# Two-layer group-normalized image self-attention with decomposed relative position biases

A Trainium2 kernel in Tile, and a series of changes to it. Each change is traced through the code, then its result is given.

The kernel runs eight (layer, image) steps of six head pairs each, with eight query tiles of 128 per pair. In each unit PE issues the scores of the next tile, VectorE adds the position terms and takes the row maximum, ScalarE exponentiates, and GpSimd normalizes and prepares the position sums two units ahead. `turn` transposes the weights in 32 by 32 blocks and moves them by DMA into `pt`, which `weigh` multiplies with the transposed V once per four tiles. Projections for the next pair and output projections of the previous image are generators that `take` advances a few matmuls per unit. PE keeps the written order under `manual_schedule`, and all other ordering comes from tracked tile dependencies and the slots of each tag.

## The inputs

The reference program's inputs, by name, type and shape:

~~~text
x: float32 [4, 32, 32, 768]
L0_conv_Wqkv: float32 [768, 2304]
L0_conv_Wproj: float32 [768, 768]
L0_conv_bproj: float32 [768]
L0_conv_rel_pos_h: float32 [63, 64]
L0_conv_rel_pos_w: float32 [63, 64]
L1_conv_qkv_w: float32 [2304, 768]
L1_conv_qkv_b: float32 [2304]
L1_conv_proj_w: float32 [768, 768]
L1_conv_proj_b: float32 [768]
L1_conv_rel_pos_h: float32 [27, 64]
L1_conv_rel_pos_w: float32 [27, 64]
~~~

## The kernel

This version passes the check below.

~~~python
from contextlib import ExitStack
import concourse.bass as bass
import concourse.tile as tile
from concourse import mybir
from concourse._compat import with_exitstack
from concourse.masks import make_identity
FP = mybir.dt.float32
AF = mybir.ActivationFunctionType
ALU = mybir.AluOpType
P = 128
B, HW, C = 4, 32, 768
S = HW * HW
NH, D = 12, 64
NC = C // P
NT = S // P
NG, GS = 32, C // 32
EPS = 1e-5
SCALE = D ** -0.5
HALF = 512
LAYERS = 2
NP = NH // 2
FULL = 2 * HW - 1
BIG = 3.0e38
@with_exitstack
def attention_blocks(ctx: ExitStack, tc: tile.TileContext, a: dict, out: bass.AP):
    nc = tc.nc
    PSUM = bass.MemoryType.PSUM
    const = ctx.enter_context(tc.tile_pool(name="const", bufs=1))
    wpool = ctx.enter_context(tc.tile_pool(name="weights", bufs=4))
    wopool = ctx.enter_context(tc.tile_pool(name="wo", bufs=2))
    xpool = ctx.enter_context(tc.tile_pool(name="x", bufs=7))
    apool = ctx.enter_context(tc.tile_pool(name="attn", bufs=7))
    qkpool = ctx.enter_context(tc.tile_pool(name="qk", bufs=2))
    vpool = ctx.enter_context(tc.tile_pool(name="v", bufs=2))
    scpool = ctx.enter_context(tc.tile_pool(name="sc", bufs=6))
    tbpool = ctx.enter_context(tc.tile_pool(name="tb", bufs=4))
    ptpool = ctx.enter_context(tc.tile_pool(name="pt", bufs=1))
    relpool = ctx.enter_context(tc.tile_pool(name="rel", bufs=2))
    iopool = ctx.enter_context(tc.tile_pool(name="io", bufs=2))
    small = ctx.enter_context(tc.tile_pool(name="small", bufs=4))
    dram = ctx.enter_context(tc.tile_pool(name="scratch", bufs=1, space=bass.MemoryType.DRAM))
    dram2 = ctx.enter_context(tc.tile_pool(name="scratch2", bufs=2, space=bass.MemoryType.DRAM))
    ps_s = ctx.enter_context(tc.tile_pool(name="ps_s", bufs=3, space=PSUM))
    ps_m = ctx.enter_context(tc.tile_pool(name="ps_m", bufs=2, space=PSUM))
    mid = [dram.tile([C, S], FP, tag=f"mid{b}", name=f"mid{b}") for b in range(B)]
    srcs = [[a["x"][b] for b in range(B)], mid]
    dsts = [mid, [out[b] for b in range(B)]]
    images = [(l, b) for l in range(LAYERS) for b in range(B)]
    NI = len(images)
    NPAIR = NI * NP
    xn_of, w_of, wo_of = {}, {}, {}
    def load_x(im):
        l, b = images[im]
        xn_of[im] = [xpool.tile([P, S], FP, tag="xn", name=f"xn_{im}_{c}") for c in range(NC)]
        for c in range(NC):
            nc.sync.dma_start(out=xn_of[im][c], in_=srcs[l][b][c * P : (c + 1) * P, :])
    def load_w(g):
        im, pair = divmod(g, NP)
        src = a[f"wqkv{images[im][0]}"][pair].rearrange("k p (c o) -> k p c o", c=NC)
        for which in range(3):
            w = wpool.tile([P, NC, P], FP, tag="w", name=f"w_{g}_{which}")
            w_of[g, which] = w
            nc.sync.dma_start(out=w, in_=src[which])
    load_x(0)
    load_w(0)
    ident = const.tile([P, P], FP, tag="ident", name="ident")
    make_identity(nc, ident)
    grp = const.tile([P, NC, NG], FP, tag="grp", name="grp")
    nc.gpsimd.memset(grp, 1.0 / GS)
    grpT = const.tile([NG, C], FP, tag="grpT", name="grpT")
    nc.gpsimd.memset(grpT, 1.0)
    for sign, base in ((1, 0), (-1, GS - 1)):
        nc.gpsimd.affine_select(
            out=grp, in_=grp, compare_op=ALU.is_ge, fill=0.0, base=base,
            pattern=[[sign * P, NC], [-sign * GS, NG]], channel_multiplier=sign,
        )
        nc.gpsimd.affine_select(
            out=grpT, in_=grpT, compare_op=ALU.is_ge, fill=0.0, base=base,
            pattern=[[sign, C]], channel_multiplier=-sign * GS,
        )
    tabs = []
    for l in range(LAYERS):
        tab = const.tile([P, 2, 2 * HW], FP, tag=f"tab{l}", name=f"tab{l}")
        nc.gpsimd.memset(tab, 0.0)
        for i, ax in enumerate("hw"):
            src = a[f"rel{ax}{l}"]
            n = src.shape[1]
            nc.sync.dma_start(out=tab[:, i, FULL - n : FULL], in_=src)
            if n < FULL:
                nc.gpsimd.tensor_copy(
                    tab[:, i, : FULL - n],
                    tab[:, i, FULL - n : FULL - n + 1].to_broadcast([P, FULL - n]),
                )
        nc.gpsimd.tensor_scalar(tab, tab, 1.0 / SCALE, None, ALU.mult)
        tabs.append(tab.rearrange("p a r -> p (a r)"))
    bo = []
    for l in range(LAYERS):
        t = const.tile([P, NC], FP, tag=f"bo{l}", name=f"bo{l}")
        nc.sync.dma_start(out=t, in_=a[f"bo{l}"])
        bo.append(t)
    bqkv = const.tile([P, 3, NP], FP, tag="bqkv", name="bqkv")
    nc.sync.dma_start(out=bqkv, in_=a["bqkv1"].rearrange("p (k n) -> p k n", k=3))
    nc.gpsimd.tensor_scalar(bqkv[:, 0, :], bqkv[:, 0, :], SCALE * SCALE, None, ALU.mult)
    mv_of = {}
    def norm_stats(im):
        xn = xn_of[im]
        mv = small.tile([P, NC, 2], FP, tag="mv", name=f"mv_{im}")
        mv_of[im] = mv
        for c in range(NC):
            st = small.tile([P, 2, 6], FP, tag="st", name=f"st_{im}_{c}")
            for i in range(2):
                nc.vector.bn_stats(st[:, i, :], xn[c][:, i * HALF : (i + 1) * HALF])
            nc.vector.bn_aggr(mv[:, c, :], st.rearrange("p i s -> p (i s)"))
    def group_mean(cols, name):
        t = ps_m.tile([P, HALF], FP, tag="m", name=f"gm_{name}")
        for c in range(NC):
            nc.tensor.matmul(
                t[0:NG, 0:1], lhsT=grp[:, c, :], rhs=cols(c), start=(c == 0), stop=(c == NC - 1)
            )
        return t[0:NG, 0:1]
    def to_channels(g, name):
        t = ps_m.tile([P, HALF], FP, tag="m", name=f"gb_{name}")
        for c in range(NC):
            nc.tensor.matmul(
                t[:, c : c + 1], lhsT=grpT[:, c * P : (c + 1) * P], rhs=g, start=True, stop=True
            )
        return t[:, 0:NC]
    def norm_apply(im):
        xn, mv, n = xn_of[im], mv_of[im], f"{im}"
        g = small.tile([NG, 4], FP, tag="g", name=f"g_{n}")
        mean = small.tile([P, NC], FP, tag="mean", name=f"mean_{n}")
        rstd = small.tile([P, NC], FP, tag="rstd", name=f"rstd_{n}")
        var = small.tile([P, NC], FP, tag="var", name=f"var_{n}")
        nc.vector.tensor_copy(g[:, 0:1], group_mean(lambda c: mv[:, c, 0:1], f"mean_{n}"))
        nc.vector.tensor_copy(mean, to_channels(g[:, 0:1], f"mean_{n}"))
        nc.vector.tensor_tensor(var, mv[:, :, 0], mean, ALU.subtract)
        nc.vector.tensor_tensor(var, var, var, ALU.mult)
        nc.vector.tensor_tensor(var, var, mv[:, :, 1], ALU.add)
        nc.vector.tensor_scalar(
            g[:, 1:2], group_mean(lambda c: var[:, c : c + 1], f"var_{n}"), EPS, None, ALU.add
        )
        nc.scalar.activation(g[:, 2:3], g[:, 1:2], AF.Sqrt)
        nc.vector.reciprocal(g[:, 3:4], g[:, 2:3])
        nc.vector.tensor_copy(rstd, to_channels(g[:, 3:4], f"rstd_{n}"))
        for c in range(NC):
            nc.vector.tensor_scalar(
                xn[c], xn[c], mean[:, c : c + 1], rstd[:, c : c + 1],
                ALU.subtract, ALU.mult,
            )
    qkv_of, v_of, rel_of, t_of = {}, {}, {}, {}
    def project_in(g, which, i):
        im, pair = divmod(g, NP)
        l = images[im][0]
        xn, w = xn_of[im], w_of[g, which]
        cols = slice(i * HALF, (i + 1) * HALF)
        if i == 0:
            pool, tag = (scpool, "sc") if which == 2 else (qkpool, "qk"[which])
            qkv_of[g, which] = pool.tile([P, S], FP, tag=tag, name=f"{'qkv'[which]}_{g}")
        to = qkv_of[g, which]
        t = ps_m.tile([P, HALF], FP, tag="m", name=f"pj_{g}_{which}_{i}")
        for c in range(NC):
            nc.tensor.matmul(
                t, lhsT=w[:, c, :], rhs=xn[c][:, cols],
                start=(c == 0), stop=(c == NC - 1),
            )
            if c < NC - 1:
                yield True
        bias = bqkv[:, which, pair : pair + 1]
        if which == 0:
            if l == 0:
                nc.scalar.activation(to[:, cols], t, AF.Copy, scale=SCALE)
            else:
                nc.scalar.activation(to[:, cols], t, AF.Identity, bias=bias, scale=SCALE * SCALE)
        elif l == 0:
            nc.vector.tensor_copy(to[:, cols], t)
        else:
            nc.vector.tensor_scalar(to[:, cols], t, bias, None, ALU.add)
        if which == 0:
            early.append(lambda: positions(g, i))
        if which == 2:
            late.append(lambda: turn_values(g, i))
        yield True
    def turn_values(g, i):
        if i == 0:
            v_of[g] = vpool.tile([P, NT, P], FP, tag="v", name=f"v_{g}")
        t = ps_m.tile([P, 4, P], FP, tag="m", name=f"vt_{g}_{i}")
        for j in range(4):
            at = 4 * i + j
            nc.tensor.transpose(t[:, j, :], qkv_of[g, 2][:, at * P : (at + 1) * P], ident)
        nc.scalar.copy(v_of[g][:, 4 * i : 4 * i + 4, :], t)
    def positions(g, i):
        l = images[g // NP][0]
        q = qkv_of[g, 0]
        if i == 0:
            t_of[g] = dram2.tile([2, S, P], FP, tag="tdr", name=f"tdr_{g}")
            rel_of[g] = relpool.tile([P, 2, 2, NT, HW], FP, tag="rel", name=f"rel_{g}")
        ps = ps_s.tile([P, 2, 4, P], FP, tag="s", name=f"tp_{g}_{i}")
        for j in range(4):
            for h in range(2):
                rows = slice(h * D, (h + 1) * D)
                at = 4 * i + j
                nc.tensor.matmul(
                    ps[:, h, j, :], lhsT=q[rows, at * P : (at + 1) * P], rhs=tabs[l][rows, :],
                    start=True, stop=True,
                )
        t = scpool.tile([P, 2, 4, P], FP, tag="sc", name=f"t_{g}_{i}")
        nc.scalar.copy(t, ps)
        td = t_of[g]
        for h in range(2):
            nc.sync.dma_start(
                out=td[h, i * HALF : (i + 1) * HALF, :].rearrange("(j p) r -> p j r", p=P),
                in_=t[:, h, :, :],
            )
        if i == 1:
            for h in range(2):
                for ax in range(2):
                    for y in range(4):
                        row = 32 * y * P + HW - 1 + 2 * HW * ax - (y if ax == 0 else 0)
                        src = bass.AP(
                            td.tensor, td[h].offset + row,
                            [[P - ax, HW], [4 * HW * P - (4 if ax == 0 else 0), NT], [1, HW]],
                        )
                        nc.sync.dma_start(out=rel_of[g][32 * y : 32 * y + 32, h, ax, :, :], in_=src)
    sc_of, tb_of, pt_of, attn_of = {}, {}, {}, {}
    def biases(g, n):
        rel = rel_of[g]
        for h in range(2):
            sc = scpool.tile([P, HW, HW], FP, tag="sc", name=f"sc_{g}_{n}_{h}")
            sc_of[g, n, h] = sc
            nc.gpsimd.tensor_tensor(
                sc, rel[:, h, 0, n, :].unsqueeze(2).to_broadcast([P, HW, HW]),
                rel[:, h, 1, n, :].unsqueeze(1).to_broadcast([P, HW, HW]), ALU.add,
            )
    def scores(g, n):
        q, k = qkv_of[g, 0], qkv_of[g, 1]
        ps = [ps_s.tile([P, S], FP, tag="s", name=f"s_{g}_{n}_{h}") for h in range(2)]
        for i in range(2):
            cols = slice(i * HALF, (i + 1) * HALF)
            for h in range(2):
                rows = slice(h * D, (h + 1) * D)
                nc.tensor.matmul(
                    ps[h][:, cols], lhsT=q[rows, n * P : (n + 1) * P], rhs=k[rows, cols],
                    start=True, stop=True,
                )
        st = small.tile([P, 3, 2], FP, tag="sm", name=f"sm_{g}_{n}")
        for h in range(2):
            sc = sc_of[g, n, h].rearrange("p y x -> p (y x)")
            nc.vector.tensor_tensor_reduce(
                out=sc, in0=ps[h], in1=sc, scale=-1.0, scalar=BIG, op0=ALU.add, op1=ALU.min,
                accum_out=st[:, 0, h : h + 1],
            )
            nc.scalar.activation(
                sc, sc, AF.Exp, bias=st[:, 0, h : h + 1], scale=-1.0,
                accum_out=st[:, 1, h : h + 1],
            )
        nc.vector.reciprocal(st[:, 2, :], st[:, 1, :])
        for h in range(2):
            sc = sc_of[g, n, h].rearrange("p y x -> p (y x)")
            nc.gpsimd.tensor_scalar(sc, sc, st[:, 2, h : h + 1], 1.0, ALU.mult, ALU.mult)
    def turn(g, n):
        half, quarter, j = n // 4, n // 2 % 2, n % 2
        for h in range(2):
            if n % 4 == 0:
                pt_of[g, half, h] = ptpool.tile(
                    [P, NT, 2, 4, 2 * HW], FP, tag=f"pt{h}", name=f"pt_{g}_{half}_{h}"
                )
            if j == 0:
                tb_of[h] = tbpool.tile([P, HW, 2, HW], FP, tag="tb", name=f"tb_{g}_{n}_{h}")
            tb, pt = tb_of[h], pt_of[g, half, h]
            nc.vector.transpose(tb[:, :, j, :], sc_of[g, n, h])
            if j == 1:
                for y in range(4):
                    for r in range(4):
                        nc.sync.dma_start(
                            out=pt[32 * y : 32 * y + 32, :, quarter, r, :],
                            in_=tb[32 * r : 32 * r + 32, y::4, :, :].rearrange("p k n i -> p k (n i)"),
                        )
    def weigh(g, half):
        if half == 0:
            attn_of[g] = apool.tile([P, S], FP, tag="attn", name=f"attn_{g}")
        av = ps_m.tile([P, HALF], FP, tag="m", name=f"av_{g}_{half}")
        for k in range(NT):
            for h in range(2):
                rows = slice(h * D, (h + 1) * D)
                nc.tensor.matmul(
                    av[rows, :], lhsT=v_of[g][:, k, rows],
                    rhs=pt_of[g, half, h][:, k].rearrange("p q r t -> p (q r t)"),
                    start=(k == 0), stop=(k == NT - 1),
                )
        for q in range(2):
            at = half * HALF + q * 2 * P
            nc.vector.tensor_copy(
                attn_of[g][:, at : at + 2 * P].rearrange("p (n r i) -> p r n i", n=2, r=4),
                av[:, q * 2 * P : (q + 1) * 2 * P].rearrange("p (r n i) -> p r n i", n=2, r=4),
            )
    def project_out(im, o, i):
        l, b = images[im]
        rows = slice(o * P, (o + 1) * P)
        cols = slice(i * HALF, (i + 1) * HALF)
        if i == 0:
            wo_of[im, o] = wopool.tile([P, NC, P], FP, tag="wo", name=f"wo_{im}_{o}")
            nc.sync.dma_start(
                out=wo_of[im, o], in_=a[f"wo{l}"][o].rearrange("p (c o) -> p c o", c=NC)
            )
        w = wo_of[im, o]
        res = iopool.tile([P, HALF], FP, tag="res", name=f"res_{im}_{o}_{i}")
        nc.sync.dma_start(out=res, in_=srcs[l][b][rows, cols])
        t = ps_m.tile([P, HALF], FP, tag="m", name=f"o_{im}_{o}_{i}")
        for c in range(NC):
            nc.tensor.matmul(
                t, lhsT=w[:, c, :], rhs=attn_of[im * NP + c][:, cols],
                start=(c == 0), stop=(c == NC - 1),
            )
            if c < NC - 1:
                yield True
        nc.vector.scalar_tensor_tensor(res, t, bo[l][:, o : o + 1], res, ALU.add, ALU.add)
        nc.sync.dma_start(out=dsts[l][b][rows, cols], in_=res)
        yield True
    early, late = [], []
    def run(todo):
        while todo:
            todo.pop(0)()
    def prepare(g):
        return [project_in(g, which, i) for which in range(3) for i in range(2)]
    def put_out(im):
        return [project_out(im, o, i) for o in range(NC) for i in range(2)]
    def take(groups, n):
        while groups and n:
            if next(groups[0], None) is None:
                groups.pop(0)
            else:
                n -= 1
    with tc.manual_schedule(engines={mybir.EngineType.PE}):
        norm_stats(0)
        norm_apply(0)
        todo = prepare(0)
        while todo:
            take(todo, 1)
            run(early)
        run(late)
        load_w(1)
        biases(0, 0)
        scores(0, 0)
        biases(0, 1)
        units = [(g, n) for g in range(NPAIR) for n in range(NT)]
        outs, todo = [], []
        for at, (g, n) in enumerate(units):
            im, pair = divmod(g, NP)
            last = pair == NP - 1
            if n == 0 and g + 1 < NPAIR:
                todo = prepare(g + 1)
            if outs and n == 2:
                todo = todo[:-4] + [x for i in range(4) for x in [outs[i], todo[i - 4]]] + outs[4:6]
                outs = outs[6:]
            if outs and n == 0 and pair == 1:
                todo = [x for i in range(3) for x in [outs[2 * i], outs[2 * i + 1], todo[i]]] + todo[3:]
                outs = []
            if n == 6 and pair == NP - 2 and im + 1 < NI:
                load_x(im + 1)
                norm_stats(im + 1)
            if n == 0 and last and im + 1 < NI:
                norm_apply(im + 1)
            if n == 2 and g + 2 < NPAIR:
                load_w(g + 2)
            run(early)
            if at + 1 < len(units):
                scores(*units[at + 1])
            if at + 2 < len(units):
                biases(*units[at + 2])
            ready = list(late)
            late.clear()
            turn(g, n)
            if not last or n > 1:
                take(todo, -(-6 * len(todo) // (NT - n)))
            if n % 4 == 1 and at > 4:
                weigh(*(units[at - 2][0], n // 4 ^ 1))
                if n == 1 and pair == 0:
                    outs = put_out(im - 1)
            run(ready)
            if n == NT - 1:
                take(todo, 6 * len(todo))
                run(early)
                run(late)
        weigh(NPAIR - 1, 1)
        outs = put_out(NI - 1)
        take(outs, 6 * len(outs))
def kernel(
    x, L0_conv_Wqkv, L0_conv_Wproj, L0_conv_bproj, L0_conv_rel_pos_h, L0_conv_rel_pos_w,
    L1_conv_qkv_w, L1_conv_qkv_b, L1_conv_proj_w, L1_conv_proj_b, L1_conv_rel_pos_h,
    L1_conv_rel_pos_w,
):
    import concourse.bacc as bacc
    import numpy as np
    from concourse.bass_utils import run_bass_kernel_spmd
    def by_pair(w):
        return w.reshape(NC, P, 3, NP, P).transpose(3, 2, 1, 0, 4).reshape(NP, 3, P, NC * P)
    def by_output(w):
        return w.reshape(NC, P, NC, P).transpose(2, 1, 0, 3).reshape(NC, P, NC * P)
    def table(r):
        r = np.asarray(r)[::-1].T
        return np.concatenate([r, r], axis=0)
    arrays = {
        "x": np.asarray(x).reshape(B, S, C).transpose(0, 2, 1),
        "wqkv0": by_pair(np.asarray(L0_conv_Wqkv)),
        "wqkv1": by_pair(np.asarray(L1_conv_qkv_w).T),
        "wo0": by_output(np.asarray(L0_conv_Wproj)),
        "wo1": by_output(np.asarray(L1_conv_proj_w).T),
        "bqkv1": np.asarray(L1_conv_qkv_b).reshape(3 * NP, P).T,
        "bo0": np.asarray(L0_conv_bproj).reshape(NC, P).T,
        "bo1": np.asarray(L1_conv_proj_b).reshape(NC, P).T,
        "relh0": table(L0_conv_rel_pos_h),
        "relw0": table(L0_conv_rel_pos_w),
        "relh1": table(L1_conv_rel_pos_h),
        "relw1": table(L1_conv_rel_pos_w),
    }
    arrays = {n: np.ascontiguousarray(v) for n, v in arrays.items()}
    nc = bacc.Bacc("TRN2", target_bir_lowering=False, num_devices=1)
    aps = {n: nc.dram_tensor(f"in_{n}", v.shape, FP, kind="ExternalInput").ap() for n, v in arrays.items()}
    out = nc.dram_tensor("out", (B, C, S), FP, kind="ExternalOutput").ap()
    with tile.TileContext(nc) as tc:
        attention_blocks(tc, aps, out)
    r = run_bass_kernel_spmd(nc, [{f"in_{n}": v for n, v in arrays.items()}], core_ids=[0])
    got = r.results[0]["out"]
    return np.ascontiguousarray(got.transpose(0, 2, 1)).reshape(B, HW, HW, C)
~~~

## The check

Each version is built for the chip and then run in the instruction-level simulator with its race detector on. The run must end, and the outputs must be finite and agree with the reference within bounds. A version can fail by a data race (a PSUM bank conflict among them), a semaphore race, a deadlock, NaN or inf, wrong values, a read of memory that it has not written, or a refusal by the build. The simulator fills memory that was never written with NaN and refuses most reads of bytes that still belong to an earlier tile. Tile gives a tile its slot at its first write; tiles of one tag take their slots in the order in which the code first writes them, while other ready work may be reordered; a deadlock over slots is found when the kernel is built.

## Change 1, to the kernel above

~~~diff
--- before.py
+++ after.py
@@ -156,7 +156,9 @@
         if i == 0:
             pool, tag = (scpool, "sc") if which == 2 else (qkpool, "qk"[which])
             qkv_of[g, which] = pool.tile([P, S], FP, tag=tag, name=f"{'qkv'[which]}_{g}")
-        to = qkv_of[g, which]
+        to = qkv_of[g, which][:, cols]
+        if which == 2:
+            to = qkv_of[g, 2].rearrange("p (k j y) -> p y k j", y=4, k=NT)[:, 2 * i : 2 * i + 2]
         t = ps_m.tile([P, HALF], FP, tag="m", name=f"pj_{g}_{which}_{i}")
         for c in range(NC):
             nc.tensor.matmul(
@@ -165,20 +167,22 @@
             )
             if c < NC - 1:
                 yield True
+        if which == 2:
+            t = t.rearrange("p (y k j) -> p y k j", y=2, k=NT)
         bias = bqkv[:, which, pair : pair + 1]
         if which == 0:
             if l == 0:
-                nc.scalar.activation(to[:, cols], t, AF.Copy, scale=SCALE)
+                nc.scalar.activation(to, t, AF.Copy, scale=SCALE)
             else:
-                nc.scalar.activation(to[:, cols], t, AF.Identity, bias=bias, scale=SCALE * SCALE)
+                nc.scalar.activation(to, t, AF.Identity, bias=bias, scale=SCALE * SCALE)
         elif l == 0:
-            nc.vector.tensor_copy(to[:, cols], t)
+            nc.vector.tensor_copy(to, t)
         else:
-            nc.vector.tensor_scalar(to[:, cols], t, bias, None, ALU.add)
+            nc.vector.tensor_scalar(to, t, bias, None, ALU.add)
         if which == 0:
             early.append(lambda: positions(g, i))
-        if which == 2:
-            late.append(lambda: turn_values(g, i))
+        if which == 2 and i == 1:
+            late.extend([lambda: turn_values(g, 0), lambda: turn_values(g, 1)])
         yield True
     def turn_values(g, i):
         if i == 0:
@@ -192,7 +196,7 @@
         l = images[g // NP][0]
         q = qkv_of[g, 0]
         if i == 0:
-            t_of[g] = dram2.tile([2, S, P], FP, tag="tdr", name=f"tdr_{g}")
+            t_of[g] = dram2.tile([S, 2 * P], FP, tag="tdr", name=f"tdr_{g}")
             rel_of[g] = relpool.tile([P, 2, 2, NT, HW], FP, tag="rel", name=f"rel_{g}")
         ps = ps_s.tile([P, 2, 4, P], FP, tag="s", name=f"tp_{g}_{i}")
         for j in range(4):
@@ -203,22 +207,21 @@
                     ps[:, h, j, :], lhsT=q[rows, at * P : (at + 1) * P], rhs=tabs[l][rows, :],
                     start=True, stop=True,
                 )
-        t = scpool.tile([P, 2, 4, P], FP, tag="sc", name=f"t_{g}_{i}")
-        nc.scalar.copy(t, ps)
+        t = scpool.tile([P, 4, 2, P], FP, tag="sc", name=f"t_{g}_{i}")
+        nc.scalar.copy(t, ps.rearrange("p h j r -> p j h r"))
         td = t_of[g]
-        for h in range(2):
-            nc.sync.dma_start(
-                out=td[h, i * HALF : (i + 1) * HALF, :].rearrange("(j p) r -> p j r", p=P),
-                in_=t[:, h, :, :],
-            )
+        nc.scalar.dma_start(
+            out=td[i * HALF : (i + 1) * HALF, :].rearrange("(j p) r -> p j r", p=P),
+            in_=t.rearrange("p j h r -> p j (h r)"),
+        )
         if i == 1:
             for h in range(2):
                 for ax in range(2):
                     for y in range(4):
-                        row = 32 * y * P + HW - 1 + 2 * HW * ax - (y if ax == 0 else 0)
+                        at = HW * y * 2 * P + h * P + HW - 1 + 2 * HW * ax - (y if ax == 0 else 0)
                         src = bass.AP(
-                            td.tensor, td[h].offset + row,
-                            [[P - ax, HW], [4 * HW * P - (4 if ax == 0 else 0), NT], [1, HW]],
+                            td.tensor, td.offset + at,
+                            [[2 * P - ax, HW], [P * 2 * P - (4 if ax == 0 else 0), NT], [1, HW]],
                         )
                         nc.sync.dma_start(out=rel_of[g][32 * y : 32 * y + 32, h, ax, :, :], in_=src)
     sc_of, tb_of, pt_of, attn_of = {}, {}, {}, {}
@@ -262,19 +265,19 @@
         for h in range(2):
             if n % 4 == 0:
                 pt_of[g, half, h] = ptpool.tile(
-                    [P, NT, 2, 4, 2 * HW], FP, tag=f"pt{h}", name=f"pt_{g}_{half}_{h}"
+                    [P, 2, 4, NT, 2 * HW], FP, tag=f"pt{h}", name=f"pt_{g}_{half}_{h}"
                 )
             if j == 0:
                 tb_of[h] = tbpool.tile([P, HW, 2, HW], FP, tag="tb", name=f"tb_{g}_{n}_{h}")
             tb, pt = tb_of[h], pt_of[g, half, h]
             nc.vector.transpose(tb[:, :, j, :], sc_of[g, n, h])
             if j == 1:
-                for y in range(4):
-                    for r in range(4):
-                        nc.sync.dma_start(
-                            out=pt[32 * y : 32 * y + 32, :, quarter, r, :],
-                            in_=tb[32 * r : 32 * r + 32, y::4, :, :].rearrange("p k n i -> p k (n i)"),
-                        )
+                td = dram2.tile([P, S * 2], FP, tag=f"td{h}", name=f"td_{g}_{n}_{h}")
+                nc.sync.dma_start(out=td, in_=tb.rearrange("p k n i -> p (k n i)"))
+                nc.sync.dma_start(
+                    out=pt[:, quarter].rearrange("p r k t -> p r (k t)"),
+                    in_=td.rearrange("(r j) (y t) -> (j y) r t", r=4, y=4),
+                )
     def weigh(g, half):
         if half == 0:
             attn_of[g] = apool.tile([P, S], FP, tag="attn", name=f"attn_{g}")
@@ -284,7 +287,7 @@
                 rows = slice(h * D, (h + 1) * D)
                 nc.tensor.matmul(
                     av[rows, :], lhsT=v_of[g][:, k, rows],
-                    rhs=pt_of[g, half, h][:, k].rearrange("p q r t -> p (q r t)"),
+                    rhs=pt_of[g, half, h][:, :, :, k, :].rearrange("p q r t -> p (q r) t"),
                     start=(k == 0), stop=(k == NT - 1),
                 )
         for q in range(2):
@@ -367,8 +370,8 @@
                 scores(*units[at + 1])
             if at + 2 < len(units):
                 biases(*units[at + 2])
-            ready = list(late)
-            late.clear()
+            ready = late[:1]
+            del late[:1]
             turn(g, n)
             if not last or n > 1:
                 take(todo, -(-6 * len(todo) // (NT - n)))
@@ -380,7 +383,6 @@
             if n == NT - 1:
                 take(todo, 6 * len(todo))
                 run(early)
-                run(late)
         weigh(NPAIR - 1, 1)
         outs = put_out(NI - 1)
         take(outs, 6 * len(outs))
~~~

The change reorders the keys within V and the transposed weights, passes weights and position terms through scratch DRAM in new layouts, and spreads `turn_values` over units. Two things are to be checked: whether `qkv_of[g, 2]` and `pt_of` put the same key at each block and partition, and whether both `turn_values` calls release V's `sc` slot before later `sc` tiles block the PE order.

`project_in` stores V through `"p (k j y) -> p y k j"`, so block `k`, column `4j + y` of `qkv_of[g, 2]` holds key `256y + 32k + j`, and `turn_values` moves it to partition `4j + y` of `v_of[g][:, k]`. In `tb`, key column `j` lies at partition `32r + j`. Reading `td` by `"(r j) (y t) -> (j y) r t"` moves it to partition `4j + y`, and the 512-long `t` covers key rows `8y + k`, 64 queries each. That is key `32(8y + k) + j`, the same one. In the scratch of `positions` one row now holds both heads, so the row steps double, `h * P` selects the head, and `rel_of` receives the same elements as before.

V's second half ends at `n` 6, or at 7 in the last pair and where `outs` fill pair 1. The two calls then run in units 7 and 0, or 0 and 1. Ahead of them PE issues `scores(*units[at + 1])`, which with three `ps_s` slots needs the first of unit `at`'s score tiles read together with its `sc` tile. With V in one of six slots, even that unit's second `sc` tile needs nothing later than unit `at - 2` transposed, whose scores PE issued in unit `at - 3`. The `t` of `positions` starts from `n` 2, and `weigh(g, 0)` runs at `n` 5, both after the second call.

Verdict: it passes the check.

Result: the version passed the check.

## Change 2, on top of change 1

~~~diff
--- before.py
+++ after.py
@@ -287,7 +287,7 @@
                 rows = slice(h * D, (h + 1) * D)
                 nc.tensor.matmul(
                     av[rows, :], lhsT=v_of[g][:, k, rows],
-                    rhs=pt_of[g, half, h][:, :, :, k, :].rearrange("p q r t -> p (q r) t"),
+                    rhs=pt_of[g, half, h][:, k].rearrange("p q r t -> p (q r t)"),
                     start=(k == 0), stop=(k == NT - 1),
                 )
         for q in range(2):
~~~

The change makes `weigh` take its `rhs` by indexing axis 1 of `pt_of[g, half, h]` with `k` and flattening the remaining axes. Two things are to be checked: whether every `k` in `range(NT)` is a valid index on that axis of the tile `turn` allocates, and whether the flattened `rhs` holds key block `k` for the `HALF` queries of `av`.

In the version it starts from, `turn` allocates `pt_of[g, half, h]` as `[P, 2, 4, NT, 2 * HW]`: 128 partitions, 2 quarters, 4 query groups, 8 key blocks and 64 queries. `[:, k]` indexes the quarter axis, whose length is 2, while `range(NT)` runs from 0 to 7. Indices 0 and 1 exist and 2 to 7 do not, so this place is a fault, but only from the third trip of the `k` loop.

At `k` 0 the slice has the shape `[128, 4, 8, 64]`. It is quarter 0 with all eight key blocks, where key block 0 with both quarters is wanted. Flattened by `"p q r t -> p (q r t)"` it has 4 * 8 * 64 = 2048 columns. The page "TensorE: Matmul & The Clock Gate" of the Trainium skill gives a matmul as `lhsT.T @ rhs`, so the output needs one column per column of `rhs`. `av[rows, :]` has `HALF` = 512.

The first call, `weigh(0, 0)` in unit 5, meets this in its first matmul, at `k` 0 and `h` 0. The build therefore stops there, before any index leaves its axis.

Verdict: the build refuses it.

Result: the version was refused by the build.

~~~text
AssertionError: matmul output free dimension mismatch: expected 2048 (rhs free dimension), but got 512
  line 423, in kernel: attention_blocks(tc, aps, out)
  line 379, in attention_blocks: weigh(*(units[at - 2][0], n // 4 ^ 1))
  line 288, in weigh: nc.tensor.matmul(
~~~

## Change 3, to the kernel above

~~~diff
--- before.py
+++ after.py
@@ -367,8 +367,8 @@
                 scores(*units[at + 1])
             if at + 2 < len(units):
                 biases(*units[at + 2])
-            ready = list(late)
-            late.clear()
+            ready = late[:1]
+            del late[:1]
             turn(g, n)
             if not last or n > 1:
                 take(todo, -(-6 * len(todo) // (NT - n)))
@@ -380,7 +380,6 @@
             if n == NT - 1:
                 take(todo, 6 * len(todo))
                 run(early)
-                run(late)
         weigh(NPAIR - 1, 1)
         outs = put_out(NI - 1)
         take(outs, 6 * len(outs))
~~~

The change runs at most one pending `turn_values` call per unit and drops the flush of `late` at each pair's end. Two things are to be checked: whether both halves of `v_of[g]` are written before `weigh(g, 0)` reads them, and whether `qkv_of[g, 2]` frees its `sc` slot before later `sc` tiles that the PE order depends on need it.

The prologue keeps its `run(late)`, so both halves of `v_of[0]` are written before the loop. For later pairs `take` spreads the six projections over the units of the pair before. V's halves end at `n` 5 and 6, so the two calls run in units 6 and 7. Where `outs` fill pair 1, and in the last pair, the halves end at `n` 6 and 7, and the calls run in unit 7 and in unit 0 of the next pair. `weigh(g, 0)` is issued at `n` 5 of pair `g`, since `n // 4 ^ 1` is 0 there, and so it follows both calls.

V takes one of six `sc` slots from its first half until the second call. In those units PE also issues `scores(*units[at + 1])`, whose second `ps_s` slot comes free when the first of unit `at`'s score tiles is read together with its `sc` tile. With five slots left, even unit `at`'s second `sc` tile needs nothing later than the first tile of unit `at - 2` transposed, and PE issued those scores in unit `at - 3`. The `t` tiles of `positions` start from `n` 2, after V is turned. No PE work ahead of a call waits on V's slot.

Verdict: it passes the check.

Result: the version passed the check.

## Change 4, on top of change 1

~~~diff
--- before.py
+++ after.py
@@ -26,10 +26,10 @@
     nc = tc.nc
     PSUM = bass.MemoryType.PSUM
     const = ctx.enter_context(tc.tile_pool(name="const", bufs=1))
-    wpool = ctx.enter_context(tc.tile_pool(name="weights", bufs=4))
+    wpool = ctx.enter_context(tc.tile_pool(name="weights", bufs=3))
     wopool = ctx.enter_context(tc.tile_pool(name="wo", bufs=2))
-    xpool = ctx.enter_context(tc.tile_pool(name="x", bufs=7))
-    apool = ctx.enter_context(tc.tile_pool(name="attn", bufs=7))
+    xpool = ctx.enter_context(tc.tile_pool(name="x", bufs=6))
+    apool = ctx.enter_context(tc.tile_pool(name="attn", bufs=6))
     qkpool = ctx.enter_context(tc.tile_pool(name="qk", bufs=2))
     vpool = ctx.enter_context(tc.tile_pool(name="v", bufs=2))
     scpool = ctx.enter_context(tc.tile_pool(name="sc", bufs=6))
~~~

The change removes one buffer from each of `wpool`, `xpool` and `apool`. Two things are to be checked: whether `load_x(im + 1)` can obtain its `xn` slots before `norm_apply(im + 1)` needs them on PE, and whether `weigh` can obtain an `attn` slot for the next image without waiting on `project_out` matmuls that its own `ps_m` tiles hold back.

The last readers of `xn_of[im]` are the projections of pair 5, which PE finishes in pair 4 at `n` 6. `load_x(im + 1)` stands in that unit and waits there for six slots, while the matmuls of `norm_apply(im + 1)` come at `n` 0 of pair 5, later in PE order. This place holds.

For `attn`, `attn_of[0]` to `attn_of[5]` fill all six slots. Every `project_out(0, o, i)` reads all six, so none is free before the twelfth group's first matmul, and PE has six of the twelve in pair 7. `weigh(6, 0)`, at `n` 5 of pair 6, puts `av` into one of two `ps_m` slots, and its copy waits for an `attn` slot.

In unit 0 of pair 7, `take` advances nine steps: six of `project_out(0, 3, 0)` and three of `project_out(0, 3, 1)`, whose open tile holds the second slot. `run(ready)` then issues `turn_values(7, 1)`, which needs a third. The open tile's remaining matmuls stand behind it on PE, `av` waits for `attn`, and `attn` waits for output projections also behind it. The circle is closed.

Verdict: it deadlocks.

Result: the version deadlocked.

~~~text
DeadlockException: Deadlock detected!
Tile xn_2_0_4323 (needed by I-4329, InstDMACopy from kernel.py::56) is waiting for a slot of tag 'xn' of pool 'x' (bufs=6); all of that tag's slots are held by xn_1_0_2013, xn_1_1_2014, xn_1_2_2015, xn_1_3_2016, xn_1_4_2017, xn_1_5_2018.
Tile attn_6_2819 (needed by I-2837, InstTensorCopy from kernel.py::295) is waiting for a slot of tag 'attn' of pool 'attn' (bufs=6); all of that tag's slots are held by attn_0_605, attn_1_952, attn_2_1299, attn_3_1646, attn_4_1993, attn_5_2419.
Tile w_9_0_3040 (needed by I-3041, InstDMACopy from kernel.py::63) is waiting for a slot of tag 'w' of pool 'weights' (bufs=3); all of that tag's slots are held by w_8_0_2597, w_8_1_2599, w_8_2_2601.
[cut]
~~~
